# Two-layer masked graph attention with residual, then top-1 expert feed-forward

A Trainium2 kernel in raw Bass, and a series of changes to it. Each change is traced through the code, then its result is given.

The first block runs two graph layers over the samples, with layer 1 lagging layer 0 by `LAG` samples, so that `slots` hands the compute engines the current unit `u`, the unit being finished `w` and the next unit `v`. For each unit the tensor engine forms scores, projections and aggregates in PSUM banks. The scalar and vector engines take exponentials, masked sums and high/low splits from those banks, and GpSimd builds masks and low parts in SBUF. The second block runs the expert feed-forward over groups of `G` samples, using a ring of `RING` input buffers and one-hot rows that switch experts off through `switch_off` and add the bias from `b2_rows`. Within a block, order between engines comes from counting semaphores, one increment per finished stage and 16 per DMA.

## The inputs

The reference program's inputs, by name, type and shape:

~~~text
x: float32 [128, 128, 384]
adj: float32 [128, 128, 128]
L0_gnn_Wl: float32 [2, 384, 384]
L0_gnn_bl: float32 [2, 384]
L0_gnn_Ws: float32 [2, 384, 384]
L0_gnn_bs: float32 [2, 384]
L0_gnn_Wr: float32 [2, 384, 384]
L0_gnn_br: float32 [2, 384]
L0_gnn_ln_w: float32 [2, 384]
L0_gnn_ln_b: float32 [2, 384]
L0_ffn_enc_w: float32 [384, 64]
L0_ffn_enc_b: float32 [64]
L0_ffn_sw_w: float32 [64, 8]
L0_ffn_sw_b: float32 [8]
L0_ffn_w1: float32 [8, 384, 64]
L0_ffn_b1: float32 [8, 64]
L0_ffn_w2: float32 [8, 64, 384]
L0_ffn_b2: float32 [8, 384]
~~~

## The kernel

This version passes the check below. Parts that the changes do not touch are left out, as marked.

~~~python
from contextlib import ExitStack
import numpy as np
import concourse.bass as bass
from concourse import mybir
F32 = mybir.dt.float32
F32R = mybir.dt.float32r
ALU = mybir.AluOpType
ACT = mybir.ActivationFunctionType
AX_X = mybir.AxisListType.X
P = 128
LN_INPUT_EPS = 1e-5
LN_LAYER_EPS = 1e-12
DENOM_EPS = 1e-10
SWITCHED_OFF = float(2 ** 40)
SPLIT = 32
MASKS = 4
def build(nc, x, adj, Wl, bl, Ws, bs, Wr, br, ln_w, ln_b,
          enc_w, enc_b, sw_w, sw_b, w1, b1, w2, b2, out):
    B, S, D = x.shape
    L = Wl.shape[0]
    C = D // P
    E, _, R = w1.shape
    Q = E * R // P
    G = 4
    NG = B // G
    TOK = G * P
    assert S == P and D == C * P and L == 2 and E * R == Q * P and TOK == 512 and NG % 4 == 0 and B >= 8
    ctx = ExitStack()
    with ctx:
        def sb(name, shape, dt=F32, where=ctx):
            return where.enter_context(nc.sbuf_tensor(name, shape, dt))
        def sem(name):
            return ctx.enter_context(nc.semaphore(name))
        def per_layer(name):
            return [sem(f"{name}{l}") for l in range(L)]
        x1_dram = nc.dram_tensor("x1_scratch", [B, S, D], F32, kind="Internal").ap()
        bank = [ctx.enter_context(nc.psum_tensor(f"bank{k}", [P, 512], F32)) for k in range(8)]
        ident = sb("ident", [P, P])
        ident_r = sb("ident_r", [P, P], F32R)
        minus_half = sb("minus_half", [P, G])
        w1_hi = sb("w1_hi", [P, C, E * R], F32R)
        w1_lo = sb("w1_lo", [P, C, E * R], F32R)
        w2_hi = sb("w2_hi", [P, Q, D], F32R)
        w2_lo = sb("w2_lo", [P, Q, D], F32R)
        b1_col = sb("b1_col", [P, Q])
        route_w = sb("route_w", [P, C, P], F32R)
        route_b = sb("route_b", [P, E])
        b2_rows = sb("b2_rows", [SPLIT + E, D], F32R)
        switch_off = sb("switch_off", [SPLIT + E, Q, P], F32R)
        enc_in = sb("enc_in", [P, C, R])
        encT = sb("encT", [R, C, P])
        sw_in = sb("sw_in", [R, E])
        encb_col = sb("encb_col", [R, 1])
        encb_wide = sb("encb_wide", [R, P])
        swb_all = sb("swb_all", [P, E])
        ones = sb("ones", [R, P])
        ROUTE = SPLIT + E
        RING = 4
        with ExitStack() as setup_ctx:
            stage = sb("stage", [P, 3, L, C, D], F32, setup_ctx)
            b2_in = sb("b2_in", [SPLIT + E, D], F32, setup_ctx)
        x1 = [sb(f"x1_{r}", [P, G, D]) for r in range(2)]
        n2 = sb("n2", [P, G, D])
        n2T_hi, n2T_lo = ([sb(f"{name}0", [P, C, TOK], F32R)] for name in ("n2T_hi", "n2T_lo"))
        oneT = [sb("oneT0", [ROUTE, TOK], F32R)]
        assert D * Q == G * D and C * E * R == G * D
        w1_in = x1[0][:].rearrange("p t d -> p (t d)").rearrange("p (c k) -> p c k", c=C)
        w2_in = x1[1][:].rearrange("p t d -> p (t d)").rearrange("p (q d) -> p q d", q=Q)
        w_pieces = ([(w1_hi[:, c, :], w1_lo[:, c, :], w1_in[:, c, :]) for c in range(C)] +
                    [(w2_hi[:, q, :], w2_lo[:, q, :], w2_in[:, q, :]) for q in range(Q)])
        def pieces(i, half):
            k = 2 * (i - 1) + half if isinstance(i, int) and i > 0 else len(w_pieces)
            return range(2 * k, min(2 * k + 2, len(w_pieces)))
        top_prob = [sb(f"top_prob{k}", [P, G]) for k in range(2)]
# ... lines 75 to 89 left out
        best = sb("best", [P, G])
        one_hot = sb("one_hot", [P, G, ROUTE], F32R)
        below_top = sb("below_top", [P, G, E])
        odds = sb("odds", [P, G, E])
        odds_sum = sb("odds_sum", [P, G])
        const_in, ffn_in = sem("const_in"), sem("ffn_in")
        wt_in = [sem(f"wt_in{l}") for l in range(L)]
        bias_in_loaded = sem("bias_in_loaded")
        bias_zeroed, b2_high_made = sem("bias_zeroed"), sem("b2_high_made")
        w_high_made, w_low_made = sem("w_high_made"), sem("w_low_made")
        zeroed, ident_made, ident_r_made = sem("zeroed"), sem("ident_made"), sem("ident_r_made")
        filled = sem("filled")
        wT_done, wT_hi_made, wT_lo_made = sem("wT_done"), sem("wT_hi_made"), sem("wT_lo_made")
        encT_done, encT_made, encb_made = sem("encT_done"), sem("encT_made"), sem("encb_made")
        route_done, route_hi_made, route_made = sem("route_done"), sem("route_hi_made"), sem("route_made")
        names = ("bn2_done mv2_done var2_done scale2_done shift2a_done shift2_done n2_act_ready n2_dve_ready "
                 "consts_made logitsT_done logitsT_ready parts_done parts_ready raw_done "
                 "logits_done top_done below_done odds_ready odds_sum_done prob_ready is_top_done "
                 "key_done best_done one_hot_ready oneT_done oneT_ready").split()
        (bn2_done, mv2_done, var2_done, scale2_done, shift2a_done, shift2_done, n2_act_ready,
         n2_dve_ready,
         consts_made, logitsT_done, logitsT_ready, parts_done, parts_ready, raw_done,
         logits_done, top_done, below_done, odds_ready, odds_sum_done, prob_ready, is_top_done,
         key_done, best_done, one_hot_ready, oneT_done, oneT_ready) = map(sem, names)
        x1_loaded = [sem(f"x1_loaded_{r}") for r in range(RING)]
        out_stored = [sem(f"out_stored_{k}") for k in range(2)]
# ... lines 116 to 125 left out
        def there(g):
            return not isinstance(g, int) or g < NG
        def ffn_tensor(pe):
# ... lines 129 to 143 left out
            def route(g, j):
# ... lines 145 to 147 left out
                else:
                    pe.wait_ge(oneT_ready, g)
                for c in range(C):
                    pe.wait_ge(n2Thi_ready, C * g + c + 1)
# ... lines 152 to 174 left out
            def hidden(g, j, q):
# ... lines 176 to 180 left out
                for c in range(C):
# ... lines 182 to 184 left out
                    pe.matmul(o, w_lo, n2T_hi[j][:, c, :], start=False, stop=False)
                pe.wait_ge(oneT_ready, g + 1)
                pe.matmul(o, switch_off[:, q, :], oneT[j][:], start=False, stop=True
                          ).then_inc(hidden_done, 1)
            def output(g, k, t):
# ... lines 190 to 195 left out
                for q in range(Q):
# ... lines 197 to 203 left out
                    pe.matmul(o, gelu_lo[:, q, tok], w2_hi[:, q, :], start=False, stop=False)
                pe.matmul(o, oneT[k][:, tok], b2_rows[:], start=False, stop=True).then_inc(y_done, 1)
            def group(g, r):
                j, following = r % 2, there(g + 1)
# ... lines 208 to 224 left out
        def ffn_scalar(act):
            def normalise(g, r):
                act.wait_ge(shift2_done, g + 1)
                if not isinstance(g, int) or g > 0:
                    act.wait_ge(n2T_done, C * g)
                for t in range(G // 2, G):
                    last = act.activation(n2[:, t, :], x1[r][:, t, :], ACT.Identity,
                                          bias=shift2[:, t:t + 1], scale=scale2[:, t:t + 1])
                last.then_inc(n2_act_ready, 1)
            def copy_tokensT(g, j, c):
                act.wait_ge(n2T_done, C * g + c + 1)
                if not isinstance(g, int) or g > 1:
                    act.wait_ge(hidden_done, Q * (g - 1))
                act.copy(n2T_hi[j][:, c, :], n2T_bank[c][:, :]).then_inc(n2Thi_ready, 1)
            def copy_logitsT(g):
                act.wait_ge(logitsT_done, g + 1)
                act.copy(logitsT[:], logitsT_bank[0:ROUTE, :]).then_inc(logitsT_ready, 1)
            def copy_one_hotT(g, k):
                act.wait_ge(oneT_done, g + 1)
                if not isinstance(g, int) or g > 1:
                    act.wait_ge(y_done, G * (g - 1))
                act.copy(oneT[k][:], logitsT_bank[0:ROUTE, :]).then_inc(oneT_ready, 1)
            def gelu(g, q):
                act.wait_ge(hidden_done, Q * g + q + 1)
                if not isinstance(g, int) or g > 0:
                    if q < Q - 1:
                        act.wait_ge(gelulo_ready, (Q - 1) * (g - 1) + q + 1)
                    else:
                        act.wait_ge(gelulast_ready, g)
                act.activation(gelu_out[:, q, :], hidden_bank[q % 2][:, :], ACT.Gelu,
                               bias=b1_col[:, q:q + 1]).then_inc(gelu_ready, 1)
# ... lines 256 to 271 left out
            def stats(g, r):
                dve.wait_ge(x1_loaded[r], 16 // RING * (g - r) + 16)
                for t in range(G):
                    last = dve.bn_stats(bn2[:, t, :], x1[r][:, t, :])
                last.then_inc(bn2_done, 1)
                dve.wait_ge(bn2_done, g + 1)
                if not isinstance(g, int) or g > 0:
                    dve.wait_ge(shift2_done, g)
                dve.nop(nofuse=True)
                for t in range(G):
                    last = dve.bn_aggr(mv2[:, t, :], bn2[:, t, :])
                last.then_inc(mv2_done, 1)
# ... lines 284 to 288 left out
            def normalise(g, r):
                dve.wait_ge(shift2_done, g + 1)
                if not isinstance(g, int) or g > 0:
                    dve.wait_ge(n2T_done, C * g)
                for t in range(G // 2):
                    last = dve.tensor_scalar(n2[:, t, :], x1[r][:, t, :], scale2[:, t:t + 1],
                                             shift2[:, t:t + 1], ALU.mult, ALU.add)
                last.then_inc(n2_dve_ready, 1)
            def gelu_low(g, q):
                dve.wait_ge(geluhi_ready, Q * g + q + 1)
                dve.tensor_tensor(gelu_lo[:, q, :], gelu_out[:, q, :], gelu_hi[:, q, :].bitcast(F32),
                                  ALU.subtract).then_inc(gelulast_ready, 1)
# ... lines 301 to 373 left out
        def ffn_gpsimd(pool):
            def token_scale(g):
# ... lines 376 to 379 left out
                pool.nop(nofuse=True)
                pool.tensor_scalar(var2[:], mv2[:, :, 1], LN_INPUT_EPS, None, ALU.add).then_inc(var2_done, 1)
                pool.wait_ge(var2_done, g + 1)
                pool.tensor_tensor(scale2[:], var2[:], minus_half[:], ALU.pow).then_inc(scale2_done, 1)
# ... lines 384 to 386 left out
                pool.nop(nofuse=True)
                pool.tensor_scalar(shift2[:], shift2a[:], -1.0, None, ALU.mult).then_inc(shift2_done, 1)
            def gelu_low(g, q):
                pool.wait_ge(geluhi_ready, Q * g + q + 1)
# ... lines 391 to 406 left out
        with gnn_ctx:
# ... lines 408 to 412 left out
            def ring_sb(n, name, shape, dt=F32):
                return [sb(f"{name}{k}", shape, dt, gnn_ctx) for k in range(n)]
# ... lines 415 to 440 left out
            mv = ring_sb(2, "mv", [P, 2])
            x_loaded, xres_loaded, x1_stored, adj_loaded = map(sem, ("x_loaded", "xres_loaded", "x1_stored", "adj_loaded"))
            bias_loaded = sem("bias_loaded")
            ln1_bn_done, ln1_stats_done = sem("ln1_bn_done"), sem("ln1_stats_done")
            ln1_eps_added, ln1_rstd_done, ln1_scale_ready = sem("ln1_eps_added"), sem("ln1_rstd_done"), sem("ln1_scale_ready")
            h_ready = per_layer("h_ready")
            masks_ready = sem("masks_ready")
            hT_done, hT_ready, hThi_ready, hTlo_ready = map(sem, ("hT_done", "hT_ready", "hThi_ready", "hTlo_ready"))
            scores_done, max_done, negmax_ready, exp_done = map(sem, ("scores_done", "max_done", "negmax_ready", "exp_done"))
            delta_ready, deltaT_done, deltaThi_ready, deltaTlo_ready = map(sem, (
                "delta_ready", "deltaT_done", "deltaThi_ready", "deltaTlo_ready"))
            sum_done, denom_done, denomsq_done = map(sem, ("sum_done", "denom_done", "denomsq_done"))
            opened = sem("opened")
            selfseed_ready, leftseed_ready, rightseed_ready = map(sem, ("selfseed_ready", "leftseed_ready", "rightseed_ready"))
            self_done, left_done, right_done, ctx_done = map(sem, ("self_done", "left_done", "right_done", "ctx_done"))
            selfterm_ready, lefthi_ready, leftlo_ready, righthi_ready, rightlo_ready = map(sem, (
                "selfterm_ready", "lefthi_ready", "leftlo_ready", "righthi_ready", "rightlo_ready"))
            bn_done, stats_done, eps_added, scale_ready, centred, tail_done, relu_done = map(sem, (
                "bn_done", "stats_done", "eps_added", "scale_ready", "centred", "tail_done", "relu_done"))
            x1_ready = sem("x1_ready")
# ... lines 461 to 464 left out
            SCORES, TURNED, EXPO = slice(0, P), slice(P, 3 * P), slice(3 * P, 4 * P)
            route_parts = setup_bank[:, C * P:C * P + (C + 1) * E]
            weight_banks = (bank[5], bank[6], bank[7])
            LAG = 2
            UNITS = L * B
            FIRST, LAST = LAG + 1, B - 2
            assert (LAST + 1 - FIRST) % MASKS == 0 and MASKS % 2 == 0 and FIRST % 2 == 1
            def place(s, l):
                if l == 0:
                    return s if isinstance(s, int) and s < LAG else s * 2 - LAG
                return s + B if isinstance(s, int) and s + LAG >= B else s * 2 + (LAG + 1)
            def known(s, l, key):
                return None if isinstance(s, int) and not 0 <= s < B else (s, l, key)
            def around(i, key, half):
                if half == 0:
                    return (known(i, 0, key), known(i - 1 - LAG, 1, key - 1 - LAG) or known(i - 1, 0, key - 1),
# ... lines 481 to 483 left out
            def slots(i, key):
                for half in range(2):
                    u, w, v = around(i, key, half)
                    if u or (isinstance(i, int) and i == B + LAG and half == 0):
                        yield half, u, w, v
            def number(u, half):
                n = place(u[0], u[1])
                return n, n % 2 if isinstance(n, int) else half
            def later(n):
                return not isinstance(n, int) or n > 0
            def steps(eng, step):
                for i in range(0, FIRST):
                    step(i, i)
                with eng.Fori(0, (LAST + 1 - FIRST) // MASKS) as four:
                    for k in range(MASKS):
                        step(four * MASKS + (FIRST + k), FIRST + k)
                for i in range(LAST + 1, B + LAG + 1):
                    step(i, i)
            CONST_LOADS, BIAS_LOADS, B2_LOADS = 7, 3, 2
            with nc.Block() as block:
                @block.sync
                def _(sp):
                    def load_x(s):
                        if later(s):
                            sp.wait_ge(h_ready[0], s)
                        sp.dma_start(x_in[:], x[s, :, :]).then_inc(x_loaded, 16)
                    def load_adj(s):
                        if later(s):
                            sp.wait_ge(masks_ready, s)
                        sp.dma_start(adj_in[:], adj[s, :, :]).then_inc(adj_loaded, 16)
                    def load_residual(s):
                        if later(s):
                            sp.wait_ge(x1_ready, s)
                        sp.dma_start(x_res[:], x[s, :, :]).then_inc(xres_loaded, 16)
                    def store_x1(s):
                        sp.wait_ge(x1_ready, s + 1)
                        sp.dma_start(x1_dram[s, :, :], x1_out[:]).then_inc(x1_stored, 16)
                    def step(i, key):
                        if known(i + 1, 0, key + 1):
                            load_x(i + 1)
                            load_adj(i + 1)
                        if known(i - LAG - 1, 1, key):
                            store_x1(i - LAG - 1)
                        if known(i - LAG, 1, key):
                            load_residual(i - LAG)
                        if isinstance(i, int) and i == B - 1:
                            sp.wait_ge(x1_stored, 16 * 2 * G)
                            sp.wait_ge(w_low_made, len(w_pieces))
                            for g in range(2):
                                sp.dma_start(x1[g][:], x1_groups[g, :, :, :]).then_inc(x1_loaded[g], 16)
                    load_x(0)
                    load_adj(0)
                    for l in range(L):
                        for m, w in enumerate((Wl, Ws, Wr)):
                            sp.dma_start(stage[:, m, l, :, :],
                                         w[l, :, :].rearrange("(c p) d -> p c d", p=P)).then_inc(wt_in[l], 16)
                    for m, b in enumerate((bl, bs, br)):
                        sp.dma_start(bias_rep[m][:], b.partition_broadcast(P)).then_inc(bias_loaded, 16)
                    sp.wait_ge(bias_zeroed, 1)
                    for row in (0, SPLIT):
                        sp.dma_start(b2_in[row:row + E, :], b2).then_inc(bias_in_loaded, 16)
                    sp.dma_start(gamma[:], ln_w.partition_broadcast(P)).then_inc(const_in, 16)
                    sp.dma_start(beta[:], ln_b.partition_broadcast(P)).then_inc(const_in, 16)
                    sp.dma_start(b1_col[:], b1.rearrange("e r -> (e r)").rearrange("(q p) -> p q", p=P),
                                 allow_slow_non_contiguous=True).then_inc(const_in, 16)
                    def first_steps(i, key):
                        step(i, key)
                        if isinstance(i, int) and i == 0:
                            sp.wait_ge(wT_done, 3 * L * C)
                            for c in range(C):
                                sp.dma_start(w1_in[:, c, :].rearrange("p (e r) -> p e r", e=E),
                                             w1[:, c * P:(c + 1) * P, :].rearrange("e p r -> p e r")).then_inc(ffn_in, 16)
                            sp.dma_start(w2_in[:, :, :],
                                         w2.rearrange("e r d -> (e r) d").rearrange("(q p) d -> p q d", p=P)
                                         ).then_inc(ffn_in, 16)
                    steps(sp, first_steps)
                    sp.wait_ge(x1_stored, 16 * B)
                @block.tensor
                def _(pe):
                    def turn_h(v, n):
                        s, l, key = v
                        pe.wait_ge(h_ready[l], s + 1)
                        if later(n):
                            pe.wait_ge(hThi_ready, n)
                        rows = h0 if l == 0 else h1[key % 2]
                        for c in range(C):
                            last = pe.transpose(hT_bank[:, c * P:(c + 1) * P], rows[:, c * P:(c + 1) * P], ident[:])
                        last.then_inc(hT_done, 1)
                    def scores(n):
                        pe.wait_ge(hT_ready, n + 1)
                        if later(n):
                            pe.wait_ge(deltaTlo_ready, n)
                        for c in range(C):
                            hc = hT[:, c * P:(c + 1) * P]
                            last = pe.matmul(score_bank[:, SCORES], hc, hc, start=(c == 0), stop=(c == C - 1))
                        last.then_inc(scores_done, 1)
                    def project(o, l, m, k):
                        for c in range(C):
                            hi, lo = hT_hi[k][:, c * P:(c + 1) * P], hT_lo[k][:, c * P:(c + 1) * P]
                            w_hi, w_lo = wT_hi[:, l, m, c, :], wT_lo[:, l, m, c, :]
                            pe.matmul(o, hi, w_hi, start=False, stop=False, skip_group_check=True)
                            pe.matmul(o, hi, w_lo, start=False, stop=False, skip_group_check=True)
                            last = pe.matmul(o, lo, w_hi, start=False, stop=(c == C - 1), skip_group_check=True)
                        return last
# ... lines 588 to 590 left out
                        pe.wait_ge(selfseed_ready, n + 1)
                        project(self_bank[:, 0:D], u[1], 1, k).then_inc(self_done, 1)
                    def project_left(u, n, k):
                        pe.wait_ge(leftseed_ready, n + 1)
                        project(left_bank[:, 0:D], u[1], 0, k).then_inc(left_done, 1)
                    def project_right(u, n, k):
                        pe.wait_ge(rightseed_ready, n + 1)
                        project(right_bank[:, 0:D], u[1], 2, k).then_inc(right_done, 1)
                    def turn_delta(n):
                        pe.wait_ge(delta_ready, n + 1)
                        pe.transpose(score_bank[:, P:2 * P], delta[:, 0, :], ident[:])
                        pe.transpose(score_bank[:, 2 * P:3 * P], delta[:, 2, :], ident[:]).then_inc(deltaT_done, 1)
                    def aggregate(n, k):
                        o = ctx_banks[k][:, 0:D]
                        pe.wait_ge(selfterm_ready, n + 1)
                        pe.wait_ge(deltaThi_ready, n + 1)
                        pe.wait_ge(leftlo_ready, n + 1)
                        up_hi, up_lo = deltaT_hi[:, 0:P], deltaT_lo[:, 0:P]
                        down_hi, down_lo = deltaT_hi[:, P:2 * P], deltaT_lo[:, P:2 * P]
                        pe.matmul(o, up_hi, left_hi[:], start=False, stop=False, skip_group_check=True)
                        pe.matmul(o, up_hi, left_lo[:], start=False, stop=False, skip_group_check=True)
                        pe.wait_ge(deltaTlo_ready, n + 1)
                        pe.matmul(o, up_lo, left_hi[:], start=False, stop=False, skip_group_check=True)
                        pe.wait_ge(righthi_ready, n + 1)
                        pe.matmul(o, down_hi, right_hi[:], start=False, stop=False, skip_group_check=True)
                        pe.matmul(o, down_lo, right_hi[:], start=False, stop=False, skip_group_check=True)
                        pe.wait_ge(rightlo_ready, n + 1)
                        pe.matmul(o, down_hi, right_lo[:], start=False, stop=True, skip_group_check=True
                                  ).then_inc(ctx_done, 1)
# ... lines 620 to 679 left out
                def _(act):
                    def exponentials(n, odd):
                        act.wait_ge(negmax_ready, n + 1)
                        if later(n):
                            act.wait_ge(delta_ready, n)
                        act.activation(score_bank[:, EXPO], score_bank[:, SCORES], ACT.Exp, bias=neg_max[odd][:, 0:1],
                                       scale=float(D) ** -0.5, accum_out=exp_sum[odd][:, 0:1]).then_inc(exp_done, 1)
                    def seed_left(u, n):
                        if later(n):
                            act.wait_ge(leftlo_ready, n)
                            act.wait_ge(lefthi_ready, n)
                        act.copy(left_bank[:, 0:D], bias_rep[0][:, u[1], :]).then_inc(leftseed_ready, 1)
                    def seed_right(u, n):
                        if later(n):
                            act.wait_ge(rightlo_ready, n)
                            act.wait_ge(righthi_ready, n)
                        act.copy(right_bank[:, 0:D], bias_rep[2][:, u[1], :]).then_inc(rightseed_ready, 1)
                    def seed_self(u, n):
                        if later(n):
                            act.wait_ge(selfterm_ready, n)
                        act.copy(self_bank[:, 0:D], bias_rep[1][:, u[1], :]).then_inc(selfseed_ready, 1)
                    def self_term(n, odd):
                        act.wait_ge(self_done, n + 1)
                        act.wait_ge(delta_ready, n + 1)
                        act.activation(ctx_banks[odd][:, 0:D], self_bank[:, 0:D], ACT.Copy,
                                       scale=sums[odd][:, 1:2]).then_inc(selfterm_ready, 1)
                    def normalise_x(s):
                        act.wait_ge(ln1_scale_ready, s + 1)
                        if later(s):
                            act.wait_ge(hT_done, place(s - 1, 0) + 1)
                        act.activation(h0[:], x_in[:], ACT.Identity, bias=ln1_shift[:, 0:1],
                                       scale=ln1_scale[:, 0:1]).then_inc(h_ready[0], 1)
                    def high_left(n):
                        act.wait_ge(left_done, n + 1)
                        if later(n):
                            act.wait_ge(ctx_done, n)
                        act.copy(left_hi[:], left_bank[:, 0:D]).then_inc(lefthi_ready, 1)
                    def high_right(n):
                        act.wait_ge(right_done, n + 1)
                        act.copy(right_hi[:], right_bank[:, 0:D]).then_inc(righthi_ready, 1)
                    def high_deltaT(n):
                        act.wait_ge(deltaT_done, n + 1)
                        act.copy(deltaT_hi[:], score_bank[:, TURNED]).then_inc(deltaThi_ready, 1)
                    def copy_hT(n, odd):
                        act.wait_ge(hT_done, n + 1)
                        if later(n):
                            act.wait_ge(scores_done, n)
                            act.wait_ge(hTlo_ready, n)
                        act.copy(hT[:], hT_bank[:, 0:D]).then_inc(hT_ready, 1)
                        if not isinstance(n, int) or n > 1:
                            act.wait_ge(right_done, n - 1)
                        act.copy(hT_hi[odd][:], hT_bank[:, 0:D]).then_inc(hThi_ready, 1)
                    def relu(w, n, odd):
                        s, l, key = w
                        act.wait_ge(tail_done, n + 1)
                        if l == 0:
                            if not isinstance(s, int) or s > 1:
                                act.wait_ge(hT_done, place(s - 2, 1) + 1)
                            act.activation(h1[key % 2][:], ctx_banks[odd][:, 0:D], ACT.Relu).then_inc(h_ready[1], 1)
                        else:
                            if later(s):
                                act.wait_ge(x1_ready, s)
                            act.activation(relu_out[:], ctx_banks[odd][:, 0:D], ACT.Relu).then_inc(relu_done, 1)
                    def high_weights(l):
                        for m in range(3):
                            for dc in range(C):
                                n = (l * 3 + m) * C + dc
                                act.wait_ge(wT_done, n + 1)
                                act.copy(wT_hi[:, l, m, dc, :], weight_banks[n % 3][:, 0:D]).then_inc(wT_hi_made, 1)
                    def step(i, key):
                        for half, u, w, v in slots(i, key):
                            if u:
                                n, odd = number(u, half)
                                exponentials(n, odd)
                                seed_left(u, n)
                                seed_right(u, n)
                                self_term(n, odd)
                            if v:
                                seed_self(v, n + 1)
                            if half == 0 and known(i + 1, 0, key + 1):
                                normalise_x(i + 1)
                            if u:
                                high_left(n)
                                high_deltaT(n)
                            if v:
                                copy_hT(n + 1, 1 - odd)
                            if u:
                                high_right(n)
                            if w:
                                relu(w, *number(w, 1 - half))
                        for piece in (*pieces(i, 0), *pieces(i, 1)):
                            act.wait_ge(ffn_in, 16 * (C + 1))
                            w_hi, _, w_raw = w_pieces[piece]
                            act.copy(w_hi, w_raw).then_inc(w_high_made, 1)
                    act.dma_start(enc_in[:], enc_w.rearrange("(c p) r -> p c r", p=P)).then_inc(const_in, 16)
                    act.dma_start(sw_in[:], sw_w).then_inc(const_in, 16)
                    act.dma_start(encb_col[:], enc_b.rearrange("(r a) -> r a", a=1)).then_inc(const_in, 16)
                    act.dma_start(swb_all[:], sw_b.partition_broadcast(P)).then_inc(const_in, 16)
                    normalise, copy_tokensT, copy_logitsT, copy_one_hotT, _ = ffn_scalar(act)
                    normalise_x(0)
                    copy_hT(0, 0)
                    for l in range(L):
# ... lines 782 to 798 left out
                def _(dve):
                    def x_stats(s):
                        dve.wait_ge(x_loaded, 16 * (s + 1))
                        dve.bn_stats(ln1_bn[:], x_in[:]).then_inc(ln1_bn_done, 1)
# ... lines 803 to 808 left out
                    def row_maximum(n, odd):
                        dve.wait_ge(scores_done, n + 1)
                        dve.tensor_reduce(row_max[odd][:], score_bank[:, SCORES], AX_X, ALU.max).then_inc(max_done, 1)
                        dve.wait_ge(max_done, n + 1)
                        dve.tensor_scalar(neg_max[odd][:], row_max[odd][:], -float(D) ** -0.5, None,
                                          ALU.mult).then_inc(negmax_ready, 1)
                    def masked_sums(u, n, odd):
                        dve.wait_ge(exp_done, n + 1)
                        dve.wait_ge(masks_ready, u[0] + 1)
                        if later(n):
                            dve.wait_ge(deltaT_done, n)
                        if not isinstance(n, int) or n > 1:
                            dve.wait_ge(selfterm_ready, n - 1)
                        mask = masks[u[2] % MASKS]
                        for side, ready in ((1, None), (0, None), (2, delta_ready)):
                            ttr = dve.tensor_tensor_reduce(delta[:, side, :], score_bank[:, EXPO], mask[:, side, :],
                                                           1.0, 0.0, ALU.mult, ALU.add, sums[odd][:, side:side + 1])
                            if ready:
                                ttr.then_inc(ready, 1)
                    def denominator(n, odd):
                        dve.wait_ge(delta_ready, n + 1)
                        dve.tensor_scalar(sum_all[odd][:], sums[odd][:, 0:1], sums[odd][:, 1:2], sums[odd][:, 2:3],
                                          ALU.add, ALU.add).then_inc(sum_done, 1)
                        dve.wait_ge(sum_done, n + 1)
                        if not isinstance(n, int) or n > 1:
                            dve.wait_ge(denomsq_done, n - 1)
                        dve.tensor_scalar(denom[odd][:], exp_sum[odd][:], DENOM_EPS, sum_all[odd][:, 0:1],
# ... lines 836 to 863 left out
                    def low_deltaT(n):
                        dve.wait_ge(deltaThi_ready, n + 1)
                        dve.tensor_tensor(deltaT_lo[:], score_bank[:, TURNED], deltaT_hi[:].bitcast(F32),
                                          ALU.subtract).then_inc(deltaTlo_ready, 1)
                    def low_weights(l):
                        for m in range(3):
                            for dc in range(C):
                                n = (l * 3 + m) * C + dc
                                dve.wait_ge(wT_hi_made, n + 1)
                                dve.tensor_tensor(wT_lo[:, l, m, dc, :], weight_banks[n % 3][:, 0:D],
                                                  wT_hi[:, l, m, dc, :].bitcast(F32),
                                                  ALU.subtract).then_inc(wT_lo_made, 1)
                    def constants():
                        dve.memset(switch_off[:].bitcast(F32), 0.0)
                        dve.memset(route_w[:].bitcast(F32), 0.0)
                        dve.memset(one_hot[:].bitcast(F32), 0.0)
                        dve.memset(ones[:], 1.0).then_inc(filled, 1)
                        dve.wait_ge(ident_made, 1)
                        dve.tensor_copy(ident_r[:], ident[:]).then_inc(ident_r_made, 1)
                        dve.wait_ge(filled, 1)
                        dve.tensor_scalar(switch_off[0:E, :, :].rearrange("k q (h r) -> k (q h) r", h=P // R),
                                          ident[0:E, 0:E].unsqueeze(2).broadcast_to([E, E, R]),
                                          SWITCHED_OFF, -SWITCHED_OFF, ALU.mult, ALU.add)
                    def expert_biases():
                        dve.wait_ge(bias_in_loaded, 16 * B2_LOADS)
                        dve.tensor_copy(b2_rows[:], b2_in[:]).then_inc(b2_high_made, 1)
                        dve.wait_ge(b2_high_made, 1)
                        dve.tensor_tensor(b2_rows[SPLIT:SPLIT + E, :], b2_in[SPLIT:SPLIT + E, :],
                                          b2_rows[SPLIT:SPLIT + E, :].bitcast(F32), ALU.subtract)
                    def router():
                        dve.wait_ge(route_done, 1)
                        by_chunk = route_parts[:, 0:C * E].rearrange("p (c e) -> p c e", c=C)
                        dve.tensor_copy(route_w[:, :, 0:E], by_chunk).then_inc(route_hi_made, 1)
                        dve.wait_ge(route_hi_made, 1)
                        dve.tensor_tensor(route_w[:, :, SPLIT:SPLIT + E], by_chunk,
                                          route_w[:, :, 0:E].bitcast(F32), ALU.subtract)
                        dve.tensor_tensor(route_b[:], route_parts[:, C * E:(C + 1) * E], swb_all[:], ALU.add
                                          ).then_inc(route_made, 1)
# ... lines 902 to 934 left out
                    def first_steps(i, key):
                        step(i, key)
                        if isinstance(i, int) and i == 0:
                            expert_biases()
                            dve.wait_ge(const_in, 16 * CONST_LOADS)
                            dve.tensor_scalar(encb_wide[:], ones[:], encb_col[:, 0:1], None, ALU.mult
                                              ).then_inc(encb_made, 1)
                            router()
                    steps(dve, first_steps)
                    stats(0, 0)
                    normalise(0, 0)
                    for c in range(C):
                        tokensT_low(0, 0, c)
                    route_first(0)
                    route_second(0)
                @block.gpsimd
                def _(pool):
                    def split_hT(n, odd):
                        pool.wait_ge(hThi_ready, n + 1)
                        if not isinstance(n, int) or n > 1:
                            pool.wait_ge(right_done, n - 1)
                        pool.tensor_tensor(hT_lo[odd][:], hT[:], hT_hi[odd][:].bitcast(F32), ALU.subtract
# ... lines 957 to 963 left out
                    def make_masks(s, key):
                        pool.wait_ge(adj_loaded, 16 * (s + 1))
                        if not isinstance(s, int) or s >= MASKS:
                            pool.wait_ge(delta_ready, place(s - MASKS, 1) + 1)
                        mask = masks[key % MASKS]
                        pool.nop(nofuse=True)
# ... lines 970 to 1023 left out
                    token_scale, exponentials, _ = ffn_gpsimd(pool)
                    pool.memset(b2_in[:], 0.0).then_inc(bias_zeroed, 1)
                    pool.memset(minus_half[:], -0.5)
                    pool.memset(ident[:], 0.0).then_inc(zeroed, 1)
# ... lines 1028 to 1035 left out
                    x_scale(0)
                    make_masks(0, 0)
                    split_hT(0, 0)
                    steps(pool, step)
                    token_scale(0)
                    exponentials(0)
        ffn_ctx = ExitStack()
        with ffn_ctx:
            x1 += [sb(f"x1_{r}", [P, G, D], F32, ffn_ctx) for r in range(2, RING)]
            oneT.append(sb("oneT1", [ROUTE, TOK], F32R, ffn_ctx))
            n2T_hi.append(sb("n2T_hi1", [P, C, TOK], F32R, ffn_ctx))
            n2T_lo.append(sb("n2T_lo1", [P, C, TOK], F32R, ffn_ctx))
            out_sb = [sb(f"out_sb{k}", [P, G, D], F32, ffn_ctx) for k in range(2)]
            gelu_out = sb("gelu_out", [P, Q, TOK], F32, ffn_ctx)
            gelu_hi = sb("gelu_hi", [P, Q, TOK], F32R, ffn_ctx)
            gelu_lo = sb("gelu_lo", [P, Q, TOK], F32R, ffn_ctx)
            def groups(eng, group):
                for g in range(RING):
                    group(g, g)
                with eng.Fori(1, NG // RING - 1) as i:
                    for r in range(RING):
                        group(i * RING + r, r)
                for g in range(NG - RING, NG):
                    group(g, g % RING)
            with nc.Block() as block:
                @block.sync
                def _(sp):
                    def load(g, r):
                        if not isinstance(g, int) or g >= RING:
                            sp.wait_ge(y_ready, G * (g - RING + 1))
                        sp.dma_start(x1[r][:], x1_groups[g, :, :, :]).then_inc(x1_loaded[r], 16)
                    def group(g, r):
                        if there(g + 2):
                            load(g + 2, (r + 2) % RING)
                        if isinstance(g, int) and g == NG - 1:
                            for t in range(G):
                                sp.wait_ge(y_ready, G * g + t + 1)
                                sp.dma_start(out_groups[g, :, t, :], out_sb[r % 2][:, t, :]
                                             ).then_inc(out_stored[r % 2], 16)
                            return
                        sp.wait_ge(y_ready, G * (g + 1))
                        sp.dma_start(out_groups[g, :, :, :], out_sb[r % 2][:]).then_inc(out_stored[r % 2], 16)
                    groups(sp, group)
                    sp.wait_ge(out_stored[0], 8 * NG)
                    sp.wait_ge(out_stored[1], 8 * NG + 16 * (G - 1))
                @block.tensor
                def _(pe):
                    *_, group = ffn_tensor(pe)
                    groups(pe, group)
                @block.scalar
                def _(act):
                    *_, group = ffn_scalar(act)
                    groups(act, group)
                @block.vector
                def _(dve):
                    stats, *_, group = ffn_vector(dve)
                    stats(1, 1)
                    groups(dve, group)
                @block.gpsimd
                def _(pool):
                    *_, group = ffn_gpsimd(pool)
                    groups(pool, group)
_INS = ["x", "adj", "L0_gnn_Wl", "L0_gnn_bl", "L0_gnn_Ws", "L0_gnn_bs", "L0_gnn_Wr", "L0_gnn_br",
        "L0_gnn_ln_w", "L0_gnn_ln_b", "L0_ffn_enc_w", "L0_ffn_enc_b", "L0_ffn_sw_w", "L0_ffn_sw_b",
        "L0_ffn_w1", "L0_ffn_b1", "L0_ffn_w2", "L0_ffn_b2"]
_OUTS = [((128, 128, 384), "float32")]
def kernel(**inputs):
# ... lines 1103 to 1108 left out
    for name in _INS:
        a = _np.ascontiguousarray(inputs[name])
        arrays[f"in_{name}_dram"] = a
        args.append(nc.dram_tensor(f"in_{name}_dram", a.shape, _mybir.dt.from_np(a.dtype), kind="ExternalInput").ap())
    for i, (shape, dtype) in enumerate(_OUTS):
        dt = _mybir.dt.from_np(_np.dtype(dtype))
        args.append(nc.dram_tensor(f"out_{i}_dram", shape, dt, kind="ExternalOutput").ap())
# ... lines 1116 to 1120 left out
~~~

## The check

Each version is built for the chip and then run in the instruction-level simulator with its race detector on. The run must end, and the outputs must be finite and agree with the reference within bounds. A version can fail by a data race (a PSUM bank conflict among them), a semaphore race, a deadlock, NaN or inf, wrong values, a read of memory that it has not written, or a refusal by the build. The simulator fills memory that was never written with NaN and refuses most reads of bytes that still belong to an earlier tile.

## Change 1, to the kernel above

~~~diff
--- before.py
+++ after.py
@@ -45,8 +45,8 @@
         b1_col = sb("b1_col", [P, Q])
         route_w = sb("route_w", [P, C, P], F32R)
         route_b = sb("route_b", [P, E])
-        b2_rows = sb("b2_rows", [SPLIT + E, D], F32R)
-        switch_off = sb("switch_off", [SPLIT + E, Q, P], F32R)
+        b2_rows = sb("b2_rows", [P, D], F32R)
+        switch_off = sb("switch_off", [P, Q, P], F32R)
         enc_in = sb("enc_in", [P, C, R])
         encT = sb("encT", [R, C, P])
         sw_in = sb("sw_in", [R, E])
@@ -62,7 +62,7 @@
         x1 = [sb(f"x1_{r}", [P, G, D]) for r in range(2)]
         n2 = sb("n2", [P, G, D])
         n2T_hi, n2T_lo = ([sb(f"{name}0", [P, C, TOK], F32R)] for name in ("n2T_hi", "n2T_lo"))
-        oneT = [sb("oneT0", [ROUTE, TOK], F32R)]
+        oneT = [sb("oneT0", [P, TOK], F32R)]
         assert D * Q == G * D and C * E * R == G * D
         w1_in = x1[0][:].rearrange("p t d -> p (t d)").rearrange("p (c k) -> p c k", c=C)
         w2_in = x1[1][:].rearrange("p t d -> p (t d)").rearrange("p (q d) -> p q d", q=Q)
@@ -99,6 +99,7 @@
         w_high_made, w_low_made = sem("w_high_made"), sem("w_low_made")
         zeroed, ident_made, ident_r_made = sem("zeroed"), sem("ident_made"), sem("ident_r_made")
         filled = sem("filled")
+        oneT_cleared = sem("oneT_cleared")
         wT_done, wT_hi_made, wT_lo_made = sem("wT_done"), sem("wT_hi_made"), sem("wT_lo_made")
         encT_done, encT_made, encb_made = sem("encT_done"), sem("encT_made"), sem("encb_made")
         route_done, route_hi_made, route_made = sem("route_done"), sem("route_hi_made"), sem("route_made")
@@ -243,7 +244,9 @@
                 act.wait_ge(oneT_done, g + 1)
                 if not isinstance(g, int) or g > 1:
                     act.wait_ge(y_done, G * (g - 1))
-                act.copy(oneT[k][:], logitsT_bank[0:ROUTE, :]).then_inc(oneT_ready, 1)
+                if isinstance(g, int) and g < 2:
+                    act.wait_ge(oneT_cleared, g + 1)
+                act.copy(oneT[k][0:ROUTE, :], logitsT_bank[0:ROUTE, :]).then_inc(oneT_ready, 1)
             def gelu(g, q):
                 act.wait_ge(hidden_done, Q * g + q + 1)
                 if not isinstance(g, int) or g > 0:
@@ -875,6 +878,7 @@
                                                   ALU.subtract).then_inc(wT_lo_made, 1)
                     def constants():
                         dve.memset(switch_off[:].bitcast(F32), 0.0)
+                        dve.memset(b2_rows[:].bitcast(F32), 0.0)
                         dve.memset(route_w[:].bitcast(F32), 0.0)
                         dve.memset(one_hot[:].bitcast(F32), 0.0)
                         dve.memset(ones[:], 1.0).then_inc(filled, 1)
@@ -886,7 +890,8 @@
                                           SWITCHED_OFF, -SWITCHED_OFF, ALU.mult, ALU.add)
                     def expert_biases():
                         dve.wait_ge(bias_in_loaded, 16 * B2_LOADS)
-                        dve.tensor_copy(b2_rows[:], b2_in[:]).then_inc(b2_high_made, 1)
+                        dve.wait_ge(filled, 1)
+                        dve.tensor_copy(b2_rows[0:SPLIT + E, :], b2_in[:]).then_inc(b2_high_made, 1)
                         dve.wait_ge(b2_high_made, 1)
                         dve.tensor_tensor(b2_rows[SPLIT:SPLIT + E, :], b2_in[SPLIT:SPLIT + E, :],
                                           b2_rows[SPLIT:SPLIT + E, :].bitcast(F32), ALU.subtract)
@@ -941,6 +946,7 @@
                                               ).then_inc(encb_made, 1)
                             router()
                     steps(dve, first_steps)
+                    dve.memset(oneT[0][:].bitcast(F32), 0.0).then_inc(oneT_cleared, 1)
                     stats(0, 0)
                     normalise(0, 0)
                     for c in range(C):
@@ -1042,7 +1048,7 @@
         ffn_ctx = ExitStack()
         with ffn_ctx:
             x1 += [sb(f"x1_{r}", [P, G, D], F32, ffn_ctx) for r in range(2, RING)]
-            oneT.append(sb("oneT1", [ROUTE, TOK], F32R, ffn_ctx))
+            oneT.append(sb("oneT1", [P, TOK], F32R, ffn_ctx))
             n2T_hi.append(sb("n2T_hi1", [P, C, TOK], F32R, ffn_ctx))
             n2T_lo.append(sb("n2T_lo1", [P, C, TOK], F32R, ffn_ctx))
             out_sb = [sb(f"out_sb{k}", [P, G, D], F32, ffn_ctx) for k in range(2)]
@@ -1089,6 +1095,7 @@
                 @block.vector
                 def _(dve):
                     stats, *_, group = ffn_vector(dve)
+                    dve.memset(oneT[1][:].bitcast(F32), 0.0).then_inc(oneT_cleared, 1)
                     stats(1, 1)
                     groups(dve, group)
                 @block.gpsimd
~~~

The change widens `b2_rows`, `switch_off` and `oneT` to `P` partitions, zeroes them with memsets, and adds `oneT_cleared`, on which `copy_one_hotT` waits for the first two groups. Two things are to be checked: whether every added row holds zero before the matmuls in `hidden` and `output` read it, and whether each memset is ordered against all other accesses to the same bytes.

In `constants` the memsets of `switch_off[:]` and `b2_rows[:]` cover 128 partitions and precede the `ones` memset that posts `filled` on the same FIFO queue. Afterwards only `switch_off` rows below `E` and `b2_rows` rows below `SPLIT + E` are rewritten. Each `oneT` is memset whole, and `copy_one_hotT` writes rows `0:ROUTE`, so the upper rows stay zero in every group. `hidden` waits for `oneT_ready`; its first count follows `oneT_cleared` 1, whose memset stands behind all of `steps(dve, first_steps)`, `expert_biases` included. The added rows therefore hold zero before `hidden` and `output` read them.

`filled` separates both constant memsets from the partial writes after them. The two `oneT` memsets post counts 1 and 2, and groups 0 and 1 wait for exactly `g + 1`; neither memset stands behind the copy that it releases, so no circle forms. Later copies wait for `y_done`. `oneT1` is new memory of the second block, where the passing kernel's `load(2, 2)` already fills `x1[2]` without a wait, so the block boundary keeps the first block's accesses away.

Verdict: it passes the check.

Result: the version passed the check.

## Change 2, to the kernel above

This one passes the check and is taken as given; a later change starts from it.

~~~diff
--- before.py
+++ after.py
@@ -447,8 +447,8 @@
             masks_ready = sem("masks_ready")
             hT_done, hT_ready, hThi_ready, hTlo_ready = map(sem, ("hT_done", "hT_ready", "hThi_ready", "hTlo_ready"))
             scores_done, max_done, negmax_ready, exp_done = map(sem, ("scores_done", "max_done", "negmax_ready", "exp_done"))
-            delta_ready, deltaT_done, deltaThi_ready, deltaTlo_ready = map(sem, (
-                "delta_ready", "deltaT_done", "deltaThi_ready", "deltaTlo_ready"))
+            sides_ready, delta_ready, deltaT_done, deltaThi_ready, deltaTlo_ready = map(sem, (
+                "sides_ready", "delta_ready", "deltaT_done", "deltaThi_ready", "deltaTlo_ready"))
             sum_done, denom_done, denomsq_done = map(sem, ("sum_done", "denom_done", "denomsq_done"))
             opened = sem("opened")
             selfseed_ready, leftseed_ready, rightseed_ready = map(sem, ("selfseed_ready", "leftseed_ready", "rightseed_ready"))
~~~

## Change 3, on top of change 2

~~~diff
--- before.py
+++ after.py
@@ -572,7 +572,7 @@
                     def scores(n):
                         pe.wait_ge(hT_ready, n + 1)
                         if later(n):
-                            pe.wait_ge(deltaTlo_ready, n)
+                            pe.wait_ge(exp_done, n)
                         for c in range(C):
                             hc = hT[:, c * P:(c + 1) * P]
                             last = pe.matmul(score_bank[:, SCORES], hc, hc, start=(c == 0), stop=(c == C - 1))
@@ -597,7 +597,9 @@
                         pe.wait_ge(rightseed_ready, n + 1)
                         project(right_bank[:, 0:D], u[1], 2, k).then_inc(right_done, 1)
                     def turn_delta(n):
-                        pe.wait_ge(delta_ready, n + 1)
+                        pe.wait_ge(sides_ready, n + 1)
+                        if later(n):
+                            pe.wait_ge(deltaTlo_ready, n)
                         pe.transpose(score_bank[:, P:2 * P], delta[:, 0, :], ident[:])
                         pe.transpose(score_bank[:, 2 * P:3 * P], delta[:, 2, :], ident[:]).then_inc(deltaT_done, 1)
                     def aggregate(n, k):
@@ -820,7 +822,7 @@
                         if not isinstance(n, int) or n > 1:
                             dve.wait_ge(selfterm_ready, n - 1)
                         mask = masks[u[2] % MASKS]
-                        for side, ready in ((1, None), (0, None), (2, delta_ready)):
+                        for side, ready in ((0, None), (2, sides_ready), (1, delta_ready)):
                             ttr = dve.tensor_tensor_reduce(delta[:, side, :], score_bank[:, EXPO], mask[:, side, :],
                                                            1.0, 0.0, ALU.mult, ALU.add, sums[odd][:, side:side + 1])
                             if ready:
~~~

The change lets `scores` wait on `exp_done`, computes side 1 last in `masked_sums`, and starts `turn_delta` on `sides_ready` plus the previous `deltaTlo_ready`. Two things are to be checked: whether the tensor engine's writes to `score_bank` stay clear of `masked_sums` reading `EXPO` there, and whether each reader of `delta`, `sums` and `TURNED` still waits for its data.

`masked_sums` now issues side 0, side 2 and side 1, each reading `score_bank[:, EXPO]`, columns 384–511. `sides_ready` is posted by the second reduction and `delta_ready` by the third. `turn_delta(0)` waits for `sides_ready` 1 alone, since `later(0)` is false. At that count the vector engine still has side 1 to run, while the tensor engine may transpose into columns 128–383. All 512 columns form one 2 KiB bank, and both accesses span 128 partitions. The count that covers side 1 is `delta_ready`, which `turn_delta` has dropped, so an `EXPO` read and a `TURNED` write meet in one bank without order. On the chip this is a real collision.

`scores(1)` holds a second fault: `exp_done` 1 does not count the read in `low_deltaT(0)`. It is met later, because `hT_ready` 2 comes from `copy_hT(1)`, issued behind `high_deltaT(0)`, which waits for the transposes' `deltaT_done` 1.

The data readers hold. `turn_delta` reads sides 0 and 2, both finished at `sides_ready`; `self_term` and `denominator` wait for `delta_ready`, now posted after all three sums; `TURNED` is guarded by `deltaTlo_ready`.

Verdict: it fails with a data race.

Result: the version failed with a data race.

~~~text
PsumBankConflict: PSUM bank conflict (core 0): PE WRITE(bank1) and the earlier DVE READ(bank1) both use PSUM bank 1, partitions 0-31, and nothing orders them: the earlier instruction is DVE instruction #33 and engine PE is only synchronized with DVE instructions through #32. Two engines may not access one 2048-byte PSUM bank within the same 32-partition quadrant at the same time, reads included and whether or not their bytes overlap (here partitions 0-127 on DVE and 0-127 on PE): the bank is one single-ported RAM per partition and the hardware does not arbitrate. On trn2 the NEFF runs to completion and NRT reports TRAINIUM_NC_ERROR_TYPE_PSUM_COLLISION (NRT_EXEC_COMPLETED_WITH_ERR, code 1004), a colliding read can return corrupted data and a colliding Activation or DVE write is mostly dropped; measured for every pairing of a PE write, an Activation read or write and a DVE read or write in one block, clean across quadrants and across banks. Order the two with a semaphore wait, or put them on different banks. (neuron-cc's scheduler fences such pairs, in a pass concourse does not run; Tile serializes the accesses to each PSUM bank.)
[cut]
~~~

## Change 4, on top of change 1

This one passes the check and is taken as given; later changes start from it.

~~~diff
--- before.py
+++ after.py
@@ -759,7 +759,8 @@
                                 self_term(n, odd)
                             if v:
                                 seed_self(v, n + 1)
-                            if half == 0 and known(i + 1, 0, key + 1):
+                            early = isinstance(i, int) and i < LAG
+                            if half == 0 and early:
                                 normalise_x(i + 1)
                             if u:
                                 high_left(n)
@@ -770,6 +771,8 @@
                                 high_right(n)
                             if w:
                                 relu(w, *number(w, 1 - half))
+                            if half == 0 and known(i + 1, 0, key + 1) and not early:
+                                normalise_x(i + 1)
                         for piece in (*pieces(i, 0), *pieces(i, 1)):
                             act.wait_ge(ffn_in, 16 * (C + 1))
                             w_hi, _, w_raw = w_pieces[piece]
~~~

## Change 5, on top of change 4

~~~diff
--- before.py
+++ after.py
@@ -881,7 +881,6 @@
                                                   ALU.subtract).then_inc(wT_lo_made, 1)
                     def constants():
                         dve.memset(switch_off[:].bitcast(F32), 0.0)
-                        dve.memset(b2_rows[:].bitcast(F32), 0.0)
                         dve.memset(route_w[:].bitcast(F32), 0.0)
                         dve.memset(one_hot[:].bitcast(F32), 0.0)
                         dve.memset(ones[:], 1.0).then_inc(filled, 1)
~~~

The change removes from `constants` the memset that zeroes all `P` partitions of `b2_rows`. Two things are to be checked: whether every row of `b2_rows` that the last matmul in `output` reads has been written by some other instruction, and whether the writes in `expert_biases` remain correctly ordered with the wait on `filled` as it now stands.

In the version it starts from, `b2_rows` is `[P, D]`, 128 partitions of 384 words, and the last matmul in `output` takes `oneT[k][:, tok]` and `b2_rows[:]`, contracting over all 128. `expert_biases` holds two writes: the `tensor_copy` into `b2_rows[0:SPLIT + E, :]` and the subtraction into `b2_rows[SPLIT:SPLIT + E, :]`. With `SPLIT = 32` both end at row 31 + `E`. The remaining 96 − `E` rows were written by the removed memset. The first bias matmul of group 0 therefore reads rows that hold nothing the kernel stored, which the check refuses. The matching `oneT` rows are zero, so finite leftovers on a chip would add nothing, but leftover NaN or infinity bits times zero would spoil the whole sum.

`filled` is still posted by the `ones` memset, so the wait in `expert_biases` passes. The copy now has no earlier write of `b2_rows` to follow, and the subtraction still waits for `b2_high_made` 1 after the copy. Order is intact at this place; the missing rows of `b2_rows` decide.

Verdict: it reads memory that it has not written, or goes out of bounds.

Result: the version read memory that it had not written, or went out of bounds.

~~~text
RuntimeError: Attempt to read data for sbuf tensor b2_rows (id: 16) accessed memory that's partially uninitialized
~~~
